# A change to a kernel

A Trainium2 kernel in raw Bass. Each change is traced through the code before it is run; then its result is given, and at the end why.

## The inputs

From the reference program:

~~~python
kernel_name = 'mk_decoder_postln_d1_seqx_r2_44c2c3'
~~~

The reference program's inputs, by name, type and shape:

~~~text
x: float32 [2, 1024, 512]
ctx_1024: float32 [2, 2048, 512]
L0_attn_Wq: float32 [512, 512]
L0_attn_bq: float32 [512]
L0_attn_Wk: float32 [512, 512]
L0_attn_bk: float32 [512]
L0_attn_Wv: float32 [512, 512]
L0_attn_bv: float32 [512]
L0_attn_Wo: float32 [512, 512]
L0_attn_bo: float32 [512]
L0_xattn_wq: float32 [512, 512]
L0_xattn_wk: float32 [512, 512]
L0_xattn_wv: float32 [512, 512]
L0_xattn_wo: float32 [512, 512]
L0_xattn_bo: float32 [512]
L0_ffn_router_w: float32 [512, 8]
L0_ffn_router_b: float32 [8]
L0_ffn_w1: float32 [8, 512, 1024]
L0_ffn_b1: float32 [8, 1024]
L0_ffn_w2: float32 [8, 1024, 512]
L0_ffn_b2: float32 [8, 512]
~~~

## The kernel

This version passes the check below. Parts that the changes do not touch are left out, as marked.

~~~python
import numpy as np
from contextlib import ExitStack
import concourse.bass as bass
from concourse import mybir
F32 = mybir.dt.float32
F32R = mybir.dt.float32r
I32 = mybir.dt.int32
U32 = mybir.dt.uint32
ALU = mybir.AluOpType
ACT = mybir.ActivationFunctionType
AX = mybir.AxisListType
P = 128
B, T, M, D = 2, 1024, 2048, 512
H, DH = 16, 32
HG = P // DH
NG = H // HG
NC = D // P
NT = T // P
NTOK = B * T
MT = M // P
HALF = 512
NH = T // HALF
E, F, TOPK = 8, 1024, 2
NF = F // P
CAP = -(-5 * NTOK * TOPK // (4 * E))
NS = CAP // P
SLOTS = E * CAP
TABLES = 4
SCALE = float(DH) ** -0.5
EPS = 1e-5
STK = 3 * DH
SHIFT = 2
RSQRT_MAGIC = 0x5F3759DF
class Engine:
    def __init__(self, handle, sem):
        self.handle, self.sem, self.count, self.queue, self.seen = handle, sem, 0, [], {}
    def wait(self, *tokens):
        for token in tokens:
            if token is None:
                continue
            sem, value = token
            if self.seen.get(id(sem), 0) < value:
                self.seen[id(sem)] = value
                self.queue.append((None, (sem, value), {}, None, 0))
    def quiet(self, fn, *args, **kw):
        self.queue.append((fn, args, kw, None, 0))
    def run(self, fn, *args, **kw):
        self.count += 1
        self.queue.append((fn, args, kw, self.sem, 1))
        return (self.sem, self.count)
    def then(self, fn, *args, **kw):
        if self.count:
            self.wait((self.sem, self.count))
        return self.run(fn, *args, **kw)
    def dma(self, stream, out, in_, **kw):
        stream.count += 16
        self.queue.append((self.handle.dma_start, (out, in_), kw, stream.sem, 16))
        return (stream.sem, stream.count)
    def indirect(self, stream, **kw):
        stream.count += 16
        self.queue.append((self.handle.indirect_dma_start, (), kw, stream.sem, 16))
        return (stream.sem, stream.count)
    def last(self):
        return (self.sem, self.count) if self.count else None
    def emit(self):
        for fn, args, kw, sem, by in self.queue:
            if fn is None:
                self.handle.wait_ge(*args)
            elif sem is None:
                fn(*args, **kw)
            else:
                fn(*args, **kw).then_inc(sem, by)
class Stream:
    def __init__(self, sem):
        self.sem, self.count = sem, 0
    def all(self):
        return (self.sem, self.count) if self.count else None
def program(nc, t):
    ctx = ExitStack()
    with ctx:
        def sem(name):
            return ctx.enter_context(nc.semaphore(name))
# ... lines 83 to 89 left out
        def stream(name):
            streams.append(Stream(sem(name)))
            return streams[-1]
        def streams_of(name, n):
            return [stream(f"{name}{i}") for i in range(n)]
        def sb(scope, name, shape, dt=F32):
            return scope.enter_context(nc.sbuf_tensor(name, shape, dt))
        V, S, G = nc.vector, nc.scalar, nc.gpsimd
        q_parts = nc.dram_tensor("q_parts", (B, H, 2, DH, T), F32).ap()
        k_parts = nc.dram_tensor("k_parts", (B, H, 2, DH, M), F32).ap()
        v_rows = nc.dram_tensor("v_rows", (B, NG, P, MT, P), F32).ap()
        one_row_parts = nc.dram_tensor("one_row_parts", (SHIFT, M), F32).ap()
        x1_rows = nc.dram_tensor("x1_rows", (NTOK, D), F32).ap()
        x2_rows = nc.dram_tensor("x2_rows", (NTOK + P, D), F32).ap()
        y_rows = nc.dram_tensor("y_rows", (NTOK + P, D), F32).ap()
        slot_tables = [nc.dram_tensor(f"slot_table{i}", (SLOTS + P, 2), F32).ap() for i in range(TABLES)]
        pairs = [ctx.enter_context(nc.psum_tensor(f"banks{2 * i}", [P, 2, HALF], F32)) for i in range(4)]
        bank_free = [None] * 8
        def bank(i):
            return pairs[i // 2][:, i % 2, :]
        def accumulate(out, operands, start=True, stop=True):
            for n, (lhsT, rhs) in enumerate(operands):
                first, last = start and n == 0, stop and n == len(operands) - 1
                issue = pe.run if n == len(operands) - 1 else pe.quiet
                done = issue(nc.tensor.matmul, out, lhsT, rhs, start=first, stop=last)
            return done
        identity = sb(ctx, "identity", [P, P])
        same_head = sb(ctx, "same_head", [P, P])
        head_of = sb(ctx, "head_of", [P, HG])
        earlier = sb(ctx, "earlier", [P, P])
        ones = sb(ctx, "ones", [P, P])
        expert_no = sb(ctx, "expert_no", [P, E])
        expert_base = sb(ctx, "expert_base", [P, E])
        router_bias = sb(ctx, "router_bias", [P, E])
        router_w = sb(ctx, "router_w", [P, NC, E])
        token_no = sb(ctx, "token_no", [P, B * NT])
        empty_row = sb(ctx, "empty_row", [P, 1])
        dump_slot = sb(ctx, "dump_slot", [P, 1])
        stats = sb(ctx, "stats", [P, 6])
        mean_var = sb(ctx, "mean_var", [P, NT, 2])
        rs_a, rs_b, rs_y = (sb(ctx, f"rsqrt_{n}", [P, NT]) for n in ("a", "b", "y"))
        const_in = stream("const_in")
        for tile, src in ((identity, t["identity"]), (same_head, t["same_head"]), (head_of, t["head_of"]),
                          (earlier, t["earlier"]), (ones, t["ones"]), (expert_no, t["expert_no"]),
                          (expert_base, t["expert_base"]), (token_no, t["token_no"]),
                          (dump_slot, t["dump_slot"]), (empty_row, t["empty_row"])):
            pool.dma(const_in, tile[:, :], src)
        pool.dma(const_in, router_bias[:, :], t["L0_ffn_router_b"].partition_broadcast(P))
        pool.dma(const_in, router_w[:, :, :], t["L0_ffn_router_w"].rearrange("(c p) e -> p c e", p=P))
        scratch_init = stream("scratch_init")
        for table in slot_tables:
            pool.dma(scratch_init, table, t["table_init"])
        pool.dma(scratch_init, x2_rows[NTOK:, :], t["zeros"])
        pool.dma(scratch_init, y_rows[NTOK:, :], t["zeros"])
        class Shelf:
            def __init__(self, at):
                self.at = at
            def __call__(self, name, shape, dt=F32):
                tensor = nc.alloc_sbuf_tensor_at(name, shape, dt, offset=self.at)
                size = 4 * int(np.prod(shape[1:]))
                self.at += -(-size // 32) * 32
                assert self.at <= nc.sbuf_top, name
                return tensor
        def rsqrt_of_variances(n):
            var, a, b, y = mean_var[:, 0:n, 1], rs_a[:, 0:n], rs_b[:, 0:n], rs_y[:, 0:n]
            dve.then(V.tensor_scalar, a, var, EPS, None, ALU.add)
            dve.then(V.tensor_scalar, y.bitcast(I32), a.bitcast(I32), 1, None, ALU.logical_shift_right)
            dve.then(V.tensor_scalar, y.bitcast(I32), y.bitcast(I32), -1.0, float(RSQRT_MAGIC), ALU.mult, ALU.add)
            dve.then(V.tensor_scalar, a, a, -0.5, None, ALU.mult)
            for _ in range(4):
                dve.then(V.tensor_tensor, b, y, y, ALU.mult)
                dve.then(V.tensor_tensor, b, b, a, ALU.mult)
                done = dve.then(V.scalar_tensor_tensor, y, b, 1.5, y, ALU.add, ALU.mult)
            return done
        def tile_statistics(row, n):
            dve.then(V.bn_stats, stats[:, :], row)
            return dve.then(V.bn_aggr, mean_var[:, n, :], stats[:, :])
        def normalise(out, row, n):
            return dve.run(V.tensor_scalar, out, row, mean_var[:, n, 0:1], rs_y[:, n:n + 1],
                           ALU.subtract, ALU.mult)
        def join(*extra):
            ends = [x.last() for x in engines] + [s.all() for s in streams] + list(extra)
            for engine in engines:
                engine.wait(*ends)
        HT = NT // NH
        b1c = sb(ctx, "b1c", [P, E, NF])
        table = sb(ctx, "table", [P, TABLES, E * NS, 2])
        tok = sb(ctx, "tok", [P, E * NS], U32)
        max4 = sb(ctx, "max4", [P, NT, HG, M // HALF])
        neg_max = sb(ctx, "neg_max", [P, NT, HG])
        max_hi = sb(ctx, "max_hi", [P, NT, HG], F32R)
        max_parts = sb(ctx, "max_parts", [P, NT, SHIFT, HG])
        TAIL_BYTES = 53504
        tail_base = (nc.sbuf_top - TAIL_BYTES) // 32 * 32
        loop_base = -(-nc.sbuf_base // 32) * 32
        put = Shelf(loop_base)
        NP = 4
        k_stack, q_stack = [put("k_stack0", [P, HG, M], F32R)], [put("q_stack0", [P, HG, T], F32R)]
        v_grp = [put(f"v_grp{i}", [P, MT, P]) for i in range(2)]
        probs = [put(f"probs{i}", [P, HG, HALF]) for i in range(NP)]
        shift_rows = put("shift_rows", [SHIFT * HG, T], F32R)
        context_base = put.at
        q_stack.append(put("q_stack1", [P, HG, T], F32R))
        k_stack.append(put("k_stack1", [P, HG, M], F32R))
        assert put.at <= tail_base
        put = Shelf(tail_base)
# ... lines 196 to 208 left out
        before = put("before", [P, HT + 1, E])
        slot_i = put("slot_i", [P, B * NT, TOPK], U32)
        entry = put("entry", [P, B * NT, TOPK, 2])
        put = Shelf(context_base)
        w_parts = {"k": [put(f"wk_{p}", [P, NC, D], F32R) for p in ("hi", "lo")],
# ... lines 214 to 241 left out
        def split(hi, lo, src, *ready):
            act.wait(*ready)
            rounded = act.run(S.activation, hi, src, ACT.Copy)
            dve.wait(rounded, *ready)
            return dve.run(V.tensor_tensor, lo, src, hi.bitcast(F32), ALU.subtract)
        def three_passes(left, right):
            return [(a, b_) for c in range(NC) for a, b_ in ((left[0][:, c], right[0][:, c]),
                                                             (left[0][:, c], right[1][:, c]),
                                                             (left[1][:, c], right[0][:, c]))]
        def columns(parts, cols):
            return [part[:, :, cols] for part in parts]
        def transpose_tile(i, row):
            for c in range(NC):
                issue = pe.run if c == NC - 1 else pe.quiet
                done = issue(nc.tensor.transpose, bank(i)[:, c * P:(c + 1) * P], row[:, c * P:(c + 1) * P],
                             identity[:, :])
            return done
        class Ring:
            def __init__(self, *banks):
                self.banks, self.turn = banks, 0
            def __call__(self):
                i = self.banks[self.turn % len(self.banks)]
                self.turn += 1
                pe.wait(bank_free[i])
                return i
        def together(main, beside, beside_units, first, last):
            done = 0
            for i, _ in enumerate(main):
                while done < min(beside_units, beside_units * (i + 1 - first) // (last - first)):
                    next(beside, None)
                    done += 1
            for _ in beside:
                pass
        def snapshot():
            return [x.last() for x in engines] + [s.all() for s in streams]
# ... lines 277 to 281 left out
        MCH = M // HALF
# ... lines 283 to 285 left out
        def load_chunk(m):
            if m < len(chunks):
                sp.wait(raw_free[m % 2])
                raw_ready[m] = sp.dma(raw_in[m % 2], raw[m % 2][:, :, :], chunks[m].rearrange("(c p) n -> p c n", p=P))
        def split_chunk(m, c):
            if m < len(chunks):
                hi, lo = src_parts[m % 2]
                chunk_ready[m] = raw_free[m % 2] = split(hi[:, c, :], lo[:, c, :], raw[m % 2][:, c, :],
                                                         raw_ready[m], chunk_used.get(m - 2))
        w_raw["k"] = raw[1]
        w_loaded, w_ready, w_used = {}, {}, {}
        def load_weight(name, src, tile, *free):
            sp.wait(*free)
            w_loaded[name] = sp.dma(w_in[name], tile[:, :, :], t[src].rearrange("(c p) n -> p c n", p=P))
        def split_weight(name, source, c):
            hi, lo = w_parts[name]
            w_ready[name] = split(hi[:, c, :], lo[:, c, :], source[:, c, :], w_loaded[name], w_used.get(name))
        load_chunk(0)
        load_weight("k", "wk_t", w_raw["k"])
# ... lines 305 to 310 left out
        tile_set = dve.run(V.memset, max_hi[:, :, :].bitcast(F32), 1.0)
        assert P * NT * HG == SHIFT * M
        ones_set = dve.run(V.memset, v_half[:, :, :, P:P + 1], 1.0)
        for c in range(NC):
# ... lines 315 to 323 left out
        def fetch_x(b, h):
            if b < B:
                sp.wait(x1_out[h].all(), x_used.get(h))
                loaded = sp.dma(x_in[h], x_nat[h][:, :, :], t["x"][b][h * HALF:(h + 1) * HALF, :]
                                .rearrange("(n p) d -> p n d", p=P))
                pool.wait(loaded, bias_ready)
                for k in range(HT):
                    x_ready[b, h] = pool.run(G.tensor_tensor, x_nat[h][:, k, :], x_nat[h][:, k, :],
                                             bias_rows["o"][:, :], ALU.add)
        sp.wait(tile_set)
        sp.dma(ones_out, one_row_parts.rearrange("r (p n) -> (r p) n", n=NT * HG),
               max_hi[:, :, :].rearrange("p n j -> p (n j)").bitcast(F32))
        fetch_x(0, 0)
        fetch_x(0, 1)
        parts_turn = 0
        def store_parts(i, done, dest):
            nonlocal parts_turn
            s = parts_turn % 2
            parts_turn += 1
            hi, lo = out_parts[s]
            bank_free[i] = stored = split(hi[:, :], lo[:, :], bank(i), done, part_out[s].all())
            sp.wait(stored)
            for part, tile in enumerate((hi, lo)):
                sp.dma(part_out[s], dest[:, part], tile[:, :].bitcast(F32))
# ... lines 348 to 352 left out
        def linear_attention_sums(b):
            for h in range(NH):
# ... lines 355 to 358 left out
                for n in range(HT):
                    x_tile = columns(src, slice(n * P, (n + 1) * P))
                    pe.wait(w_ready["k"])
                    i = main_bank()
# ... lines 363 to 369 left out
                    if m == 0 and n == 0:
                        for c in range(NC):
                            split_weight("v", w_raw["v"], c)
                    yield
                    pe.wait(w_ready["v"])
                    i = main_bank()
# ... lines 376 to 386 left out
                    split_chunk(m + 1, n)
                    yield
                for g in range(NG):
                    s = g % 2
                    pe.wait(w_ready["q"])
                    i = main_bank()
                    done = chunk_used[m] = accumulate(
                        bank(i), three_passes(columns(w_parts["q"], slice(g * P, (g + 1) * P)), src))
                    dve.wait(done, low_free[s])
                    below = dve.run(V.tensor_scalar, low[s][:, :], bank(i), bq_col[:, g:g + 1], 0.0, ALU.add, ALU.min)
                    act.wait(below)
                    act.run(S.activation, low[s][:, :], low[s][:, :], ACT.Exp)
                    above = bank_free[i] = act.run(S.activation, pre[s][:, :], bank(i), ACT.Relu,
                                                   bias=bq_col[:, g:g + 1])
                    dve.wait(above, q_used.get(h), w_ready["q"])
                    queries_ready[b, h] = low_free[s] = dve.run(V.tensor_tensor, q_t[:, g, h * HALF:(h + 1) * HALF],
                                                            pre[s][:, :], low[s][:, :], ALU.add)
                    yield
                    if g == 0:
                        pe.wait(keys_ready, ones_set)
                        for gg in range(NG):
# ... lines 408 to 412 left out
                            if h == 0:
                                bank_free[i] = dve.run(V.tensor_copy, kv_part[:, gg, :], bank(i)[:, 0:P + 1])
                            else:
                                bank_free[i] = dve.run(V.tensor_tensor, kv_part[:, gg, :], bank(i)[:, 0:P + 1],
                                                       kv_part[:, gg, :], ALU.add)
                        if h == NH - 1:
                            dve.wait(bank_free[i], kv_used[0], const_in.all())
                            for gg in range(NG):
                                dve.run(V.tensor_tensor, kv[:, gg, 0:P], kv_part[:, gg, 0:P], same_head[:, :], ALU.mult)
                                kv_ready[b] = dve.run(V.tensor_scalar, kv[:, gg, P:P + HG], head_of[:, :],
                                                      kv_part[:, gg, P:P + 1], None, ALU.mult)
                        if m == B * NH - 1:
                            load_weight("k", "xwk_t", xw_raw["k"], keys_used[0])
                            load_weight("v", "xwv_t", xw_raw["v"], keys_used[0])
                        yield
                    elif m == B * NH - 1:
                        for c in range(NC):
# ... lines 430 to 432 left out
        SUM_UNITS = NH * (2 * HT + NG + 1)
        def attention_rows(b):
            att_ready, att_used, att_t_ready, att_t_used = {}, {}, {}, [None]
            x1_ready, x1_t_ready = {}, {}
            def heads_of_tile(n):
                pe.wait(kv_ready[b], queries_ready[b, n // HT])
                dve.wait(att_used.get(n - 2))
                for pair in range(NG // 2):
                    i = side_bank()
# ... lines 442 to 445 left out
                    both = bank(i)[:, 0:2 * (P + HG)].rearrange("p (k w) -> p k w", k=2)
                    hs = slice(pair * 2 * HG, (pair + 1) * 2 * HG)
                    dve.wait(done)
                    dve.run(V.tensor_scalar, den[:, hs].rearrange("p (k h) -> p k h", k=2),
# ... lines 450 to 459 left out
            def transpose_heads(n):
                pe.wait(att_ready[n], const_in.all())
                i = side_bank()
                done = att_used[n] = transpose_tile(i, att[n % 2])
                act.wait(done, att_t_used[0])
                att_t_ready[n] = bank_free[i] = act.run(
                    S.activation, att_t[:, :, :].rearrange("p g n -> p (g n)"), bank(i), ACT.Copy)
            def project(n):
                rows = x_nat[n // HT][:, n % HT, :]
                pe.wait(att_t_ready[n], w_loaded["o"])
                i = side_bank()
                done = att_t_used[0] = accumulate(bank(i), [(att_t[:, g, :], wo[:, g, :]) for g in range(NG)])
                dve.wait(done, x_ready[b, n // HT])
                bank_free[i] = dve.run(V.tensor_tensor, rows, bank(i), rows, ALU.add)
                tile_statistics(rows, n % HT)
            def stage(n):
                if 2 <= n:
                    project(n - 2)
                if 1 <= n <= NT:
                    transpose_heads(n - 1)
                if n < NT:
                    heads_of_tile(n)
            def layernorm(h):
                dve.wait(rsqrt_of_variances(HT))
                for k in range(HT):
                    x1_ready[h] = normalise(x_nat[h][:, k, :], x_nat[h][:, k, :], k)
                sp.wait(x1_ready[h])
                first = b * T + h * HALF
                sp.dma(x1_out[h], x1_rows[first:first + HALF, :].rearrange("(n p) d -> p n d", p=P), x_nat[h][:, :, :])
            def transpose_x1(h, k):
                for k in (k, k + 1):
                    pe.wait(x1_ready[h])
                    i = side_bank()
                    done = x_used[h] = transpose_tile(i, x_nat[h][:, k, :])
                    act.wait(done, x1_t_used[0])
                    x1_t_ready[h] = bank_free[i] = act.run(S.activation, x1_t[:, :, k * P:(k + 1) * P],
                                                           bank(i).rearrange("p (c n) -> p c n", c=NC), ACT.Copy)
            def queries(h, g):
                pe.wait(x1_t_ready[h], w_loaded["xq"])
                i = side_bank()
                done = x1_t_used[0] = accumulate(bank(i), [(wxq[:, c, g * P:(g + 1) * P], x1_t[:, c, :])
                                                           for c in range(NC)])
                store_parts(i, done, q_parts[b, g * HG:(g + 1) * HG, :, :, h * HALF:(h + 1) * HALF])
            for n in range(HT + 2):
                stage(n)
                yield
            layernorm(0)
            stage(HT + 2)
            yield
            transpose_x1(0, 0)
            stage(HT + 3)
            yield
            transpose_x1(0, 2)
            fetch_x(b + 1, 0)
            stage(HT + 4)
            yield
            queries(0, 0)
            stage(HT + 5)
            yield
            layernorm(1)
            for g in range(1, NG):
                queries(0, g)
                yield
            for k in (0, 2):
                transpose_x1(1, k)
                yield
            fetch_x(b + 1, 1)
            for g in range(NG):
                queries(1, g)
                yield
        x1_t_used = [None]
        ROW_UNITS = NT + 2 + NG - 1 + 2 + NG
        def context(b):
            for mc in range(MCH):
# ... lines 534 to 537 left out
                for u in range(NG):
                    i = main_bank()
                    done = accumulate(bank(i), three_passes(columns(w_parts["k"], slice(u * P, (u + 1) * P)), src))
                    store_parts(i, done, k_parts[b, u * HG:(u + 1) * HG, :, :, mc * HALF:(mc + 1) * HALF])
                    yield
                    s = u % 2
                    i = main_bank()
                    done = chunk_used[m] = accumulate(
                        bank(i), three_passes(columns(src, slice(u * P, (u + 1) * P)), w_parts["v"]))
                    act.wait(done, v_out[s].all(), low_free[s])
                    copied = bank_free[i] = act.run(S.activation, pre[s][:, :], bank(i), ACT.Copy)
# ... lines 549 to 551 left out
                    split_chunk(m + 1, u)
                    yield
        CONTEXT_UNITS = MCH * 2 * NG
        assert HT == NC == NG == HALF // P
        for _ in linear_attention_sums(0):
# ... lines 557 to 561 left out
        if True:
            groups = [(b, g) for b in range(B) for g in range(NG)]
            KCH = M // HALF
# ... lines 565 to 571 left out
            def load_k(n, c, free=None):
                if n >= len(groups) or c >= KCH:
                    return
                b, g = groups[n]
                src = k_parts[b, g * HG:(g + 1) * HG, :, :, c * HALF:(c + 1) * HALF]
                dst = k_stack[n % 2][:, :, c * HALF:(c + 1) * HALF].bitcast(F32)
                sp.wait(free)
                sp.dma(k_in[n % 2][c], dst[0:2 * DH], src.rearrange("j l r m -> (l r) j m"))
                k_ready[n, c] = sp.dma(k_in[n % 2][c], dst[2 * DH:STK], src[:, 0].rearrange("j r m -> r j m"))
            def load_q(n, h, free=None):
                if n >= len(groups):
                    return
                b, g = groups[n]
                src = q_parts[b, g * HG:(g + 1) * HG, :, :, h * HALF:(h + 1) * HALF]
                dst = q_stack[n % 2][:, :, h * HALF:(h + 1) * HALF].bitcast(F32)
                sp.wait(free)
                sp.dma(q_in[n % 2][h], dst[0:DH], src[:, 0].rearrange("j r m -> r j m"))
                q_ready[n, h] = sp.dma(q_in[n % 2][h], dst[DH:STK], src.rearrange("j l r m -> (l r) j m"))
            def load_v(n, free=None):
                if n >= len(groups):
                    return
                b, g = groups[n]
                sp.wait(free)
                v_ready[n] = sp.dma(v_in[n % 2], v_grp[n % 2][:, :, :], v_rows[b, g])
            NUM, DEN = 6, 7
            next_score_bank, next_s_bank = Ring(0, 1, 2), Ring(3, 4, 5)
            def max_pass(n, ring):
                ks, qs = k_stack[n % 2], q_stack[n % 2]
                for mc in range(KCH):
                    pe.wait(k_ready[n, mc])
                    for nt in range(NT):
                        pe.wait(q_ready[n, nt * P // HALF])
                        for j in range(HG):
# ... lines 605 to 608 left out
                            bank_free[i] = dve.run(V.reduce_max, max4[:, nt, j, mc:mc + 1], bank(i), AX.X)
                            yield
            shift_taken = [None]
            PREPARE_UNITS = KCH * NT * HG + 2
            def prepare(n, ring):
                yield from max_pass(n, ring)
                dve.wait(shift_taken[0])
                dve.then(V.tensor_reduce, neg_max[:, :, :], max4[:, :, :, :], AX.X, ALU.max)
                dve.then(V.tensor_scalar, neg_max[:, :, :], neg_max[:, :, :], -1.0, None, ALU.mult)
                dve.then(V.tensor_copy, max_hi[:, :, :], neg_max[:, :, :])
                dve.then(V.tensor_copy, max_parts[:, :, 0, :], max_hi[:, :, :].bitcast(F32))
                parts_ready = dve.then(V.tensor_tensor, max_parts[:, :, 1, :], neg_max[:, :, :],
                                       max_hi[:, :, :].bitcast(F32), ALU.subtract)
                yield
                yield
                pe.wait(parts_ready)
                for h in range(NH):
                    i = ring()
                    for q in range(HALF // P):
                        nt = h * (HALF // P) + q
                        done = accumulate(bank(i)[0:SHIFT * HG, q * P:(q + 1) * P],
                                          [(max_parts[:, nt, :, :].rearrange("p l j -> p (l j)"), identity[:, :])])
                    act.wait(done, shift_in[(n - 1) % 2].all())
                    rows = bank_free[i] = act.run(S.activation, shift_rows[:, h * HALF:(h + 1) * HALF],
                                                  bank(i)[0:SHIFT * HG, :], ACT.Copy)
                shift_taken[0] = done
                sp.wait(rows, q_free[n % 2])
                for part in range(SHIFT):
                    shift_ready[n] = sp.dma(shift_in[n % 2], q_stack[n % 2][STK + part:STK + part + 1, :, :].bitcast(F32),
                                            shift_rows[part * HG:(part + 1) * HG, :].bitcast(F32))
# ... lines 639 to 643 left out
            def one_rows(n):
                for j in range(HG):
                    ones_ready[n] = sp.dma(ones_in, k_stack[n][STK:STK + SHIFT, j, :].bitcast(F32), one_row_parts)
            def first_group():
                load_q(0, 0)
                load_k(0, 0)
                for i, _ in enumerate(prepare(0, side_bank)):
                    if i == 0:
                        load_q(0, 1)
                        one_rows(0)
                    if i % (NT * HG) == NT:
                        load_k(0, 1 + i // (NT * HG))
                    yield
                load_v(0)
            sp.wait(*attention_end)
# ... lines 659 to 663 left out
            def fetch_rows(b, hh):
                ys = y_nat[hh]
                sp.wait(x2_out[hh].all(), rows_used.get(hh))
                y_ready = sp.dma(y_in[hh], ys[:, :, :], x1_rows[(b * NT + hh * HT) * P:(b * NT + (hh + 1) * HT) * P, :]
                                 .rearrange("(n p) d -> p n d", p=P))
                pool.wait(y_ready, xwo_ready)
                for k in range(HT):
                    rows_ready[b, hh] = pool.run(G.tensor_tensor, ys[:, k, :], ys[:, k, :], xbo_row[:, :], ALU.add)
            def project_rows(b, hh, chunks):
                ys = y_nat[hh]
                for k in range(HT):
# ... lines 675 to 682 left out
                    if NG - 1 in chunks:
                        tile_statistics(ys[:, k, :], k)
                    yield
            def rows_of(b, hh):
                ys = y_nat[hh]
                yield from project_rows(b, hh, [NG - 1])
                dve.wait(rsqrt_of_variances(HT))
                x2_ready = [normalise(ys[:, k, :], ys[:, k, :], k) for k in range(HT)]
                sp.wait(x2_ready[-1])
                first = (b * NT + hh * HT) * P
                for rows in (x2_rows, y_rows):
                    sp.dma(x2_out[hh], rows[first:first + HT * P, :].rearrange("(n p) d -> p n d", p=P), ys[:, :, :])
                yield
                x2_t_ready, x2_t_free = [None] * HT, [None] * HT
                def transpose_rows(k):
                    pe.wait(x2_ready[k])
                    i = next_s_bank()
                    for c in range(NC):
                        issue = pe.run if c == NC - 1 else pe.quiet
                        done = issue(nc.tensor.transpose, bank(i)[:, c * P:(c + 1) * P],
                                     ys[:, k, c * P:(c + 1) * P], identity[:, :])
                    rows_used[hh] = done
                    act.wait(done, x2_t_free[k - 2] if k >= 2 else None)
                    x2_t_ready[k] = bank_free[i] = act.run(
                        S.activation, x2_t[k % 2][:, :, :].rearrange("p c n -> p (c n)"), bank(i), ACT.Copy)
                def logits(k):
                    pe.wait(x2_t_ready[k])
                    i = next_s_bank()
                    x2_t_free[k] = done = accumulate(bank(i)[:, 0:E], [(x2_t[k % 2][:, c, :], router_w[:, c, :])
                                                                      for c in range(NC)])
                    dve.wait(done)
                    bank_free[i] = dve.run(V.tensor_tensor, lg[:, k, :], bank(i)[:, 0:E], router_bias[:, :], ALU.add)
                transpose_rows(0)
                transpose_rows(1)
                yield
                for k in range(HT):
                    logits(k)
                    if k + 2 < HT:
                        transpose_rows(k + 2)
                    yield
                def per_tile(x):
                    return x[:, :].unsqueeze(2).to_broadcast([P, HT, E])
                def per_expert(x):
                    return x[:, :].unsqueeze(1).to_broadcast([P, HT, E])
                def third(x, k):
                    return x[:, :, k:k + 1].to_broadcast([P, HT, E])
# ... lines 729 to 731 left out
                ex_ready = act.run(S.activation, ex8[:, :, :], lg[:, :, :], ACT.Exp)
                yield
                dve.wait(ex_ready)
                dve.then(V.reduce_sum, col["sum"][:, :], ex8[:, :, :], AX.X)
                dve.then(V.reciprocal, col["r"][:, :], col["sum"][:, :])
                dve.wait(dve.then(V.tensor_tensor, pr[:, :, :], ex8[:, :, :], per_tile(col["r"]), ALU.mult))
                for k in range(HT):
                    top_done = dve.run(V.max, top8[:, k, :], pr[:, k, :])
# ... lines 740 to 747 left out
                for k in range(HT):
                    before_ready = dve.then(V.tensor_tensor, before[:, k + 1, :], before[:, k, :], ms[:, k, :],
                                            ALU.add)
                yield
                pe.wait(before_ready)
                i = next_s_bank()
                for k in range(HT):
                    ranks_done = accumulate(bank(i)[:, k * E:(k + 1) * E],
                                            [(earlier[:, :], ms[:, k, :]), (ones[:, :], before[:, k, :])])
                rank = bank(i)[:, 0:HT * E].rearrange("p (n e) -> p n e", n=HT)
                dve.then(V.tensor_tensor, col["s"][:, :], top8[:, :, 0], top8[:, :, 1], ALU.add)
                dve.then(V.tensor_scalar, col["s"][:, :], col["s"][:, :], 1e-9, None, ALU.max)
                dve.then(V.reciprocal, col["r"][:, :], col["s"][:, :])
                dve.wait(ranks_done)
                dve.run(V.tensor_scalar, kp[:, :, :], rank, float(CAP), None, ALU.is_lt)
                bank_free[i] = dve.then(V.tensor_tensor, sv[:, :, :], rank, per_expert(expert_base), ALU.add)
                tiles = slice(b * NT + hh * HT, b * NT + (hh + 1) * HT)
                for k, oh in enumerate((oh0, oh1)):
                    dve.then(V.tensor_tensor, picked[:, :, :], oh[:, :, :], sv[:, :, :], ALU.mult)
                    dve.then(V.reduce_sum, col["slot"][:, :], picked[:, :, :], AX.X)
                    dve.then(V.tensor_tensor, picked[:, :, :], oh[:, :, :], kp[:, :, :], ALU.mult)
                    dve.then(V.reduce_sum, col["k"][:, :], picked[:, :, :], AX.X)
                    dve.then(V.tensor_scalar, col["slot"][:, :], col["slot"][:, :], dump_slot[:, :], None,
                             ALU.subtract)
                    dve.then(V.tensor_tensor, col["slot"][:, :], col["slot"][:, :], col["k"][:, :], ALU.mult)
                    dve.then(V.tensor_scalar, col["slot"][:, :], col["slot"][:, :], dump_slot[:, :], None, ALU.add)
                    dve.then(V.tensor_copy, slot_i[:, tiles, k], col["slot"][:, :])
                    dve.run(V.tensor_tensor, entry[:, tiles, k, 1], top8[:, :, k], col["r"][:, :], ALU.mult)
                    entry_ready = dve.run(V.tensor_copy, entry[:, tiles, k, 0], token_no[:, tiles])
                pool.wait(entry_ready, scratch_init.all())
                for n in range(tiles.start, tiles.stop):
                    for k in range(TOPK):
                        which = (n % 2) * TOPK + k
                        pool.wait(table_out[which].all())
                        pool.indirect(table_out[which], out=slot_tables[which],
                                      out_offset=bass.IndirectOffsetOnAxis(ap=slot_i[:, n, k:k + 1], axis=0),
                                      in_=entry[:, n, k, :], in_offset=None)
                yield
            sides = []
            def side():
                while sides:
                    try:
                        next(sides[0])
                        return
                    except StopIteration:
                        sides.pop(0)
            divisions = []
            PIECE = HALF // 8
            def divide(pieces):
                nonlocal divided
                for _ in range(min(pieces, len(divisions))):
                    copied, b, g, h, q = divisions.pop(0)
                    dve.wait(copied, heads_free.get((h, g)))
                    cols = slice(q * PIECE, (q + 1) * PIECE)
                    dve.run(V.reciprocal, den_c[:, cols], den_c[:, cols])
                    divided = heads_ready[h, g, q * PIECE // P] = dve.then(
                        V.tensor_tensor, heads_t[:, g, h * HALF + q * PIECE:h * HALF + (q + 1) * PIECE],
                        num_c[:, cols], den_c[:, cols], ALU.mult)
                    if q == HALF // PIECE - 1:
                        if g == NG - 2:
                            sides.append(project_rows(b, h, list(range(NG - 1))))
                        if g == NG - 1:
                            sides.append(rows_of(b, h))
            pending = []
            clock = 0
            def denominators(until):
                while pending and pending[0][0] <= until:
                    _, q, summed, mt, b, g, h = pending.pop(0)
                    pe.wait(summed)
                    if mt == 1:
                        pe.wait(bank_free[DEN])
                    for j in range(HG):
                        den_done = accumulate(bank(DEN)[j * DH:(j + 1) * DH, :],
                                              [(ones[:, 0:DH], probs[q][:, j, :])],
                                              start=mt == 1, stop=mt == MT - 1)
                    probs_free[q] = (den_done,)
                    if mt == MT - 1:
                        act.wait(den_done, divided)
                        bank_free[DEN] = copied = act.run(S.activation, den_c[:, :], bank(DEN), ACT.Copy)
                        divisions.extend((copied, b, g, h, q) for q in range(HALF // PIECE))
            divided = None
            for n, (b, g) in enumerate(groups):
                ks, qs, vs = k_stack[n % 2], q_stack[n % 2], v_grp[n % 2]
                ahead = prepare(n + 1, next_s_bank) if n + 1 < len(groups) else None
                todo = PREPARE_UNITS if ahead else 0
                steps = [(h, mt) for h in range(NH) for mt in range(MT)]
                FIRST, LAST = (0 if n else 4), 28
                issued = 0
                allowed = 0
                def maxima(count=1):
                    nonlocal issued, ahead
                    while ahead and count and issued < allowed:
                        next(ahead)
                        issued += 1
                        count -= 1
                    if ahead and issued == todo:
                        for _ in ahead:
                            pass
                        ahead = None
                def scores(h, mt, p, heads):
                    pe.wait(k_ready[n, mt * P // HALF], q_ready[n, h], shift_ready[n], ones_ready.get(n))
                    act.wait(*(probs_free[p] or ()))
                    for j in heads:
                        i = next_score_bank()
                        done = accumulate(bank(i), [(ks[0:STK + SHIFT, j, mt * P:(mt + 1) * P],
                                                     qs[0:STK + SHIFT, j, h * HALF:(h + 1) * HALF])])
                        act.wait(done)
                        exp_done = bank_free[i] = act.run(S.activation, probs[p][:, j, :], bank(i), ACT.Exp,
                                                          scale=SCALE)
                    maxima()
                    return p, exp_done, done
                def next_probs():
                    nonlocal probs_turn
                    probs_turn += 1
                    return (probs_turn - 1) % NP
                current = scores(*steps[0], next_probs(), range(HG))
                for s, (h, mt) in enumerate(steps):
                    p, exp_done, _ = current
                    denominators(clock)
                    maxima()
                    if ahead:
                        allowed = max(0, min(todo, -(-todo * (s + 1 - FIRST) // (LAST - FIRST))))
                    if n == 0 and s == 1:
                        for engine in (sp, act, dve, pool):
# ... lines 872 to 899 left out
                    if mt % 2 == 0:
                        even = p, num_done
                    else:
                        adder, handle = (dve, V) if n == len(groups) - 1 else (pool, G)
                        adder.wait(exp_done, even[1])
                        summed = adder.run(handle.tensor_tensor, probs[even[0]][:, :, :], probs[even[0]][:, :, :],
# ... lines 906 to 946 left out
        def fetch_w1(e):
            if e < E:
                sp.wait(raw_free.get(1))
                raw_ready[e, 1] = sp.dma(w1_in, w1_raw[:, :, :],
                                         t["L0_ffn_w1"][e].rearrange("(c p) f -> p c f", p=P))
        def fetch_w2(e):
            if e < E:
                sp.wait(raw_free.get(2))
                raw_ready[e, 2] = sp.dma(w2_in, w2_raw[:, :, :],
                                         t["L0_ffn_w2"][e].rearrange("(c p) d -> p c d", p=P))
        def split_w1(e, c, used):
            if e < E:
                dve.wait(used)
                split_ready[e, 1] = raw_free[1] = split(w1_hi[:, c, :], w1_lo[:, c, :], w1_raw[:, c, :],
                                                        used, raw_ready[e, 1])
        def split_w2(e, f, used):
            if e < E:
                dve.wait(used)
                split_ready[e, 2] = raw_free[2] = split(w2_hi[:, f:f + 2, :], w2_lo[:, f:f + 2, :],
                                                        w2_raw[:, f:f + 2, :], used, raw_ready[e, 2])
# ... lines 967 to 989 left out
        spare = table[:, 1, :, 0]
        dve.then(V.tensor_scalar, spare, number, 0.0, empty_row[:, :], ALU.is_equal, ALU.mult)
        dve.then(V.tensor_tensor, spare, spare, number, ALU.add)
        dve.then(V.tensor_scalar, spare, spare, -1.0, None, ALU.add)
# ... lines 994 to 997 left out
        def gather(e, i):
            if e < E:
                pool.wait(xg_free[i])
                xg_ready[e, i] = pool.indirect(
                    xg_in[i], out=xg[i][:, :], out_offset=None, in_=x2_rows,
                    in_offset=bass.IndirectOffsetOnAxis(ap=tok[:, e * NS + i:e * NS + i + 1], axis=0))
        next_t_bank, next_o_bank = Ring(4, 5), Ring(6, 7)
        xe_ready = {}
        def transposes(e, i, used):
# ... lines 1007 to 1010 left out
            for c in range(NC):
                issue = pe.run if c == NC - 1 else pe.quiet
                done = issue(nc.tensor.transpose, bank(k)[:, c * P:(c + 1) * P], xg[i][:, c * P:(c + 1) * P],
                             identity[:, :])
            xg_free[i] = done
            dve.wait(used)
            cols = slice(i * P, (i + 1) * P)
            xe_ready[e] = bank_free[k] = split(xe_hi[:, :, cols], xe_lo[:, :, cols],
                                               bank(k).rearrange("p (c n) -> p c n", c=NC), done, used)
        for i in range(NS):
# ... lines 1021 to 1031 left out
        HC = CAP // 2
        PARTS1 = ((w1_hi, xe_hi), (w1_hi, xe_lo), (w1_lo, xe_hi))
        PARTS2 = ((hid_hi, w2_hi), (hid_hi, w2_lo), (hid_lo, w2_hi))
        for e in range(E):
# ... lines 1036 to 1038 left out
            for f in range(NF):
# ... lines 1040 to 1042 left out
                for n, (w, x) in enumerate(terms):
                    for h in range(2):
                        last = n == len(terms) - 1
                        issue = pe.run if last and h else pe.quiet
                        done = issue(nc.tensor.matmul, pairs[pr_][:, h, 0:HC], w, x[:, h * HC:(h + 1) * HC],
                                     start=n == 0, stop=last)
                act.wait(done, hid_free[f % 2])
                hid_done = bank_free[2 * pr_] = bank_free[2 * pr_ + 1] = act.run(
                    S.activation, hid[f % 2][:, :].rearrange("p (h n) -> p h n", h=2), pairs[pr_][:, :, 0:HC],
                    ACT.Gelu, bias=b1c[:, e, f:f + 1])
                dve.wait(out_done_e)
                hid_ready = hid_free[f % 2] = split(hid_hi[:, f, :], hid_lo[:, f, :], hid[f % 2][:, :],
                                                    hid_done, out_done_e)
                if e and f < NF // 2:
                    split_w2(e, 2 * f, out_done_e)
            fetch_w2(e + 1)
            hidden_done = done
            pe.wait(split_ready[e, 2])
            for i in range(NS):
                transposes(e + 1, i, hidden_done)
                gather(e + 2, i)
                k = next_o_bank()
                if i == 0:
                    pe.wait(hid_ready)
                out_done_e = done = accumulate(bank(k), [(a[:, f, i * P:(i + 1) * P], w[:, f, :])
                                                         for f in range(NF) for a, w in PARTS2])
                s = eo_turn % 3
                eo_turn += 1
                dve.wait(done, b2_ready[e], eo_free[s])
                b2_free[e % 2] = bank_free[k] = dve.run(V.tensor_tensor, eo[s][:, :], bank(k), b2s[e % 2][:, :],
                                                        ALU.add)
                eo_ready = dve.then(V.tensor_scalar, eo[s][:, :], eo[s][:, :],
                                    weight[:, e * NS + i:e * NS + i + 1], None, ALU.mult)
                pool.wait(eo_ready, y_add.all())
                eo_free[s] = pool.indirect(
                    y_add, out=y_rows, in_=eo[s][:, :], in_offset=None, compute_op=ALU.add,
                    out_offset=bass.IndirectOffsetOnAxis(ap=tok[:, e * NS + i:e * NS + i + 1], axis=0))
                if i < NC:
                    split_w1(e + 1, i, hidden_done)
            fetch_w1(e + 2)
        added = y_add.all()
        join()
        with ExitStack() as scope:
            yf = Shelf(loop_base)("y_final", [P, B * NT, D])
            y_in2 = streams_of("yf_in", 4)
            Q4 = B * NT // 4
            for q in range(4):
                rows = y_rows[q * Q4 * P:(q + 1) * Q4 * P, :].rearrange("(n p) d -> p n d", p=P)
                sp.wait(added)
                sp.dma(y_in2[q], yf[:, q * Q4:(q + 1) * Q4, :], rows)
            out_flat = t["out"].rearrange("b s d -> (b s) d")
            for q in range(4):
                dve.wait(y_in2[q].all())
                for n in range(Q4):
                    dve.then(V.bn_stats, stats[:, :], yf[:, q * Q4 + n, :])
                    dve.then(V.bn_aggr, mean_var[:, n, :], stats[:, :])
                dve.wait(rsqrt_of_variances(Q4))
                for n in range(Q4):
                    done = normalise(yf[:, q * Q4 + n, :], yf[:, q * Q4 + n, :], n)
                act.wait(done)
                act.dma(out_done[q % 2], out_flat[q * Q4 * P:(q + 1) * Q4 * P, :].rearrange("(n p) d -> p n d", p=P),
                        yf[:, q * Q4:(q + 1) * Q4, :])
            act.wait(*[s.all() for s in streams])
        block = ctx.enter_context(nc.Block())
        @block.tensor
        def _(_eng):
            pe.emit()
        @block.vector
        def _(_eng):
            dve.emit()
        @block.scalar
        def _(_eng):
            act.emit()
        @block.gpsimd
        def _(_eng):
            pool.emit()
        @block.sync
        def _(_eng):
            sp.emit()
def kernel(**inputs):
    import concourse.bacc as _bacc
    from concourse.bass_utils import run_bass_kernel_spmd as _run
    arrays = {n: np.ascontiguousarray(inputs[n]) for n in (
        "x", "L0_attn_bk", "L0_attn_bv", "L0_attn_bo", "L0_xattn_bo", "L0_ffn_router_w",
        "L0_ffn_router_b", "L0_ffn_w1", "L0_ffn_w2", "L0_ffn_b2")}
    arrays["x_t"] = np.ascontiguousarray(np.transpose(inputs["x"], (0, 2, 1)))
    arrays["ctx_t"] = np.ascontiguousarray(np.transpose(inputs["ctx_1024"], (0, 2, 1)))
    arrays["bq_cols"] = np.ascontiguousarray(np.reshape(inputs["L0_attn_bq"], (NG, P)).transpose(1, 0))
    arrays["b1_cols"] = np.ascontiguousarray(np.reshape(inputs["L0_ffn_b1"], (E, NF, P)).transpose(2, 0, 1))
    for short, name in (("wq_t", "L0_attn_Wq"), ("wk_t", "L0_attn_Wk"), ("wv_t", "L0_attn_Wv"),
                        ("wo_t", "L0_attn_Wo"), ("xwq_t", "L0_xattn_wq"), ("xwk_t", "L0_xattn_wk"),
                        ("xwv_t", "L0_xattn_wv"), ("xwo_t", "L0_xattn_wo")):
        arrays[short] = np.ascontiguousarray(np.transpose(inputs[name], (1, 0)))
    lane, f32 = np.arange(P), np.float32
    arrays["identity"] = np.eye(P, dtype=f32)
# ... lines 1138 to 1142 left out
    arrays["expert_no"] = np.tile(np.arange(E, dtype=f32), (P, 1))
    arrays["expert_base"] = np.tile(np.arange(E, dtype=f32) * CAP, (P, 1))
    arrays["token_no"] = (np.arange(B * NT)[None, :] * P + lane[:, None] + 1).astype(f32)
    arrays["dump_slot"] = (SLOTS + lane[:, None]).astype(f32)
    arrays["empty_row"] = (NTOK + 1 + lane[:, None]).astype(f32)
# ... lines 1148 to 1150 left out
    for name, a in arrays.items():
        t[name] = nc.dram_tensor(f"in_{name}", a.shape, mybir.dt.from_np(a.dtype), kind="ExternalInput").ap()
        ins[f"in_{name}"] = a
    t["out"] = nc.dram_tensor("out_0", (B, T, D), F32, kind="ExternalOutput").ap()
# ... lines 1155 to 1158 left out
~~~

## The check

Each version is built for the chip and then run in the instruction-level simulator with its race detector on. The run must end, and the outputs must be finite and agree with the reference within bounds. A version can fail by a data race, a semaphore race, a deadlock, NaN or inf, wrong values, a read of memory that it has not written, or a refusal by the build. The simulator fills memory that was never written with NaN and refuses most reads of bytes that still belong to an earlier tile.

## Change 1, to the kernel above

~~~diff
--- before.py
+++ after.py
@@ -127,6 +127,8 @@
         dump_slot = sb(ctx, "dump_slot", [P, 1])
         stats = sb(ctx, "stats", [P, 6])
         mean_var = sb(ctx, "mean_var", [P, NT, 2])
+        stats4 = sb(ctx, "stats4", [P, B * NT // 4, 6])
+        neg_shift = sb(ctx, "neg_shift", [P, NT])
         rs_a, rs_b, rs_y = (sb(ctx, f"rsqrt_{n}", [P, NT]) for n in ("a", "b", "y"))
         const_in = stream("const_in")
         for tile, src in ((identity, t["identity"]), (same_head, t["same_head"]), (head_of, t["head_of"]),
@@ -150,13 +152,14 @@
                 self.at += -(-size // 32) * 32
                 assert self.at <= nc.sbuf_top, name
                 return tensor
-        def rsqrt_of_variances(n):
-            var, a, b, y = mean_var[:, 0:n, 1], rs_a[:, 0:n], rs_b[:, 0:n], rs_y[:, 0:n]
+        def rsqrt_of_variances(n, first=0):
+            cols = slice(first, first + n)
+            var, a, b, y = mean_var[:, cols, 1], rs_a[:, cols], rs_b[:, cols], rs_y[:, cols]
             dve.then(V.tensor_scalar, a, var, EPS, None, ALU.add)
             dve.then(V.tensor_scalar, y.bitcast(I32), a.bitcast(I32), 1, None, ALU.logical_shift_right)
             dve.then(V.tensor_scalar, y.bitcast(I32), y.bitcast(I32), -1.0, float(RSQRT_MAGIC), ALU.mult, ALU.add)
             dve.then(V.tensor_scalar, a, a, -0.5, None, ALU.mult)
-            for _ in range(4):
+            for _ in range(3):
                 dve.then(V.tensor_tensor, b, y, y, ALU.mult)
                 dve.then(V.tensor_tensor, b, b, a, ALU.mult)
                 done = dve.then(V.scalar_tensor_tensor, y, b, 1.5, y, ALU.add, ALU.mult)
@@ -782,7 +785,7 @@
                         pool.indirect(table_out[which], out=slot_tables[which],
                                       out_offset=bass.IndirectOffsetOnAxis(ap=slot_i[:, n, k:k + 1], axis=0),
                                       in_=entry[:, n, k, :], in_offset=None)
-                yield
+                    yield
             sides = []
             def side():
                 while sides:
@@ -831,7 +834,7 @@
                 ahead = prepare(n + 1, next_s_bank) if n + 1 < len(groups) else None
                 todo = PREPARE_UNITS if ahead else 0
                 steps = [(h, mt) for h in range(NH) for mt in range(MT)]
-                FIRST, LAST = (0 if n else 4), 28
+                FIRST, LAST = (0 if n else 4), 30
                 issued = 0
                 allowed = 0
                 def maxima(count=1):
@@ -1084,6 +1087,7 @@
         join()
         with ExitStack() as scope:
             yf = Shelf(loop_base)("y_final", [P, B * NT, D])
+            normalised = {}
             y_in2 = streams_of("yf_in", 4)
             Q4 = B * NT // 4
             for q in range(4):
@@ -1093,12 +1097,23 @@
             out_flat = t["out"].rearrange("b s d -> (b s) d")
             for q in range(4):
                 dve.wait(y_in2[q].all())
+                first = q % 2 * Q4
+                dve.wait(normalised.get(q - 2))
                 for n in range(Q4):
-                    dve.then(V.bn_stats, stats[:, :], yf[:, q * Q4 + n, :])
-                    dve.then(V.bn_aggr, mean_var[:, n, :], stats[:, :])
-                dve.wait(rsqrt_of_variances(Q4))
+                    done = dve.run(V.bn_stats, stats4[:, n, :], yf[:, q * Q4 + n, :])
+                dve.wait(done)
                 for n in range(Q4):
-                    done = normalise(yf[:, q * Q4 + n, :], yf[:, q * Q4 + n, :], n)
+                    dve.run(V.bn_aggr, mean_var[:, first + n, :], stats4[:, n, :])
+                rs_ready = rsqrt_of_variances(Q4, first)
+                dve.wait(rs_ready)
+                cols = slice(first, first + Q4)
+                act.wait(dve.run(V.scalar_tensor_tensor, neg_shift[:, cols], mean_var[:, cols, 0], -1.0,
+                                 rs_y[:, cols], ALU.mult, ALU.mult))
+                for n in range(Q4):
+                    row = yf[:, q * Q4 + n, :]
+                    normalised[q] = done = act.run(S.activation, row, row, ACT.Identity,
+                                                   bias=neg_shift[:, first + n:first + n + 1],
+                                                   scale=rs_y[:, first + n:first + n + 1])
                 act.wait(done)
                 act.dma(out_done[q % 2], out_flat[q * Q4 * P:(q + 1) * Q4 * P, :].rearrange("(n p) d -> p n d", p=P),
                         yf[:, q * Q4:(q + 1) * Q4, :])
~~~

### Trace

1. The diff, hunk by hunk.
- Constants: adds `stats4` [128, 4, 6] and `neg_shift` [128, 8] in SBUF ahead of `loop_base`.
- `rsqrt_of_variances(n, first=0)`: columns `first:first+n` of `mean_var`, `rs_a`, `rs_b`, `rs_y`; Newton steps 4 to 3.
- `rows_of`: the last `yield` moves into the loop over `n`, beside the indirect DMAs on `table_out`.
- `FIRST, LAST`: 28 becomes 30, pacing `prepare`.
- Final phase: a `normalised` dict; `bn_stats` into `stats4` with `run`; `bn_aggr` into columns 0-3 or 4-7; a new `scalar_tensor_tensor` into `neg_shift`; normalisation moves from the Vector engine to the Scalar engine as `ACT.Identity` with pointer bias and scale.

2. Space. `stats4` takes 96 bytes and `neg_shift` 32, so 128 in all. From `loop_base`: `k_stack0` 32768, `q_stack0` 16384, `v_grp` 16384, `probs` 32768, `shift_rows` 4096, `q_stack1` 16384, `k_stack1` 32768, giving 151552. Visible constants, rounded to 32 bytes each: identity, same_head, earlier, ones 2048; head_of 32; expert_no, expert_base, router_bias 96; router_w 128; token_no 64; empty_row and dump_slot 64; stats 32; mean_var 64; three rsqrt tiles 96; b1c 256; table 1280 (CAP = 640, NS = 5); tok 160; max4 512; neg_max 128; max_hi 128; max_parts 256. The sum is 5344. The Trainium skill's SBUF page gives about 208 KiB usable, 212992 bytes. Minus the tail, `tail_base` is a little under 159488. Before: 5344 + 151552 = 156896. After: 157024, leaving about 2,300 under `assert put.at <= tail_base`. The shelf at `context_base` is partly left out, so its own total cannot be formed; a growth of 128 bytes leaves only a small doubt there.

3. Three Newton steps: enough? The magic seed is off by about 3.4%. One step gives about 1.8e-3, two about 5e-6, three about 4e-11, below fp32 rounding. The seed arithmetic in fp32 rounds an integer near 1.6e9 by at most some 64 units in the last bits, negligible against 3.4%. The form is unchanged: `a` holds -0.5·var, and `y = (b + 1.5)·y`. Closed by the arithmetic. Earlier callers pass `HT` = 4 and first = 0, so they read the same columns as before.

4. The moved `yield`. For tiles 0-3, after the two `pool.indirect` calls of each n, control returns to the caller, four times instead of once. Could foreign work slip between and damage a source? The DMA reads `slot_i[:, n, k]` and `entry[:, n, k, :]`, indexed by the global tile n in 0..15, which no other `rows_of` rewrites. The pool queue got `pool.wait(entry_ready, scratch_init.all())` ahead of tile 0, and later pool instructions stay behind it in that queue. Each scatter also waits `table_out[which].all()`, evaluated at the call. No PSUM bank is held: `bank_free[i]` for the rank bank is set before the first new yield.

5. Could the three extra units push the next generator too late? `sides` is a FIFO, so `rows_of(0, 1)` still follows `rows_of(0, 0)` and the shared `col`, `pr`, `before` tiles see the same order. The reuse of `heads_t` by batch 1 needs `heads_free` recorded first. `project_rows(0, 1, [0, 1, 2])` is appended when g = 2 finishes, a whole group before batch 1 begins, and the g = 3 column is rewritten only at group 7. The places that call `side`, the `fetch_rows` calls and the final drain are left out; a fixed-step `fetch_rows(1, 1)` recorded before the delayed transposes would be a hazard, but no printed line shows it.

6. `LAST` = 30. `PREPARE_UNITS` = 4·8·4 + 2 = 130. For n = 1: s = 0 allows ceil(130/30) = 5, s = 14 allows 65, s = 29 allows 130. For n = 0: s = 3 allows 0, s = 4 allows 5, s = 29 allows 130. The group has 32 steps, so steps 29-31 can still issue the remainder. The required rate falls from 5.42 to 5 per step for n = 0 and from 4.64 to 4.33 afterwards, so the calls of `maxima` that kept pace before still do so. Does later work break an order? `k_ready[n + 1, mc]` is read later, never earlier, than its load. The shift rows are stored after `sp.wait(rows, q_free[n % 2])`, and `scores` of the next group waits `shift_ready[n]`. The remaining `maxima` calls are left out; nothing shown makes the remainder miss.

7. Final phase, q = 0. The Vector queue waits `y_in2[0]`, then four `bn_stats` write `stats4[:, 0..3, :]`, disjoint 24-byte pieces. `dve.wait(done)` names the fourth count; Vector is strict FIFO on one counting semaphore, so all four have landed. Four `bn_aggr` write `mean_var[:, 0..3, :]`. The first `dve.then` in the rsqrt waits the latest count, which covers all four. The Vector page warns that its drain is no data fence; each read here has a semaphore wait instead.

8. `neg_shift`: `dve.wait(rs_ready)` precedes it. The operands are out, in0 = mean, scalar -1.0, in1 = `rs_y`, ops mult, mult: -mean·rstd. All are [128, 4] in SBUF from partition 0, so the quadrants match. `act.wait(...)` takes this token, and its higher count also covers `rs_y`. The ScalarE page gives `func(scale * in + bias)` with [128, 1] pointer operands, so Identity yields rstd·x - mean·rstd, the right value. The row was loaded by a DMA that Vector waited on, and Scalar waits on Vector, so the chain reaches the in-place write after `bn_stats` has read it.

9. q = 1 uses columns 4-7 of 8: `mean_var`, `rs_*` and `neg_shift` all have NT = 8 columns. Scalar may still read columns 0-3 from q = 0; bytes are disjoint. `stats4` is rewritten from index 0, but its q = 0 readers were waited for by the rsqrt chain. q = 2 returns to columns 0-3: does anything hold it back from Scalar's reads of `rs_y` and `neg_shift`? `dve.wait(normalised.get(q - 2))` names the fourth activation of q = 0. The multiply's read of `mean_var[:, 0:4, 0]` in q = 0 is covered by q = 1's `then` waits. q = 3 waits on q = 1 likewise.

10. Output store. `act.wait(done)` now names Scalar's own count after the fourth activation, and `act.dma` follows. Scalar is FIFO with completion increments, so all four rows have landed. The last `act.wait` over all streams ends the program. Could a cycle form? Vector q = 2 waits Scalar q = 0, which waits only Vector q = 0: no cycle. Before the phase, `join()` orders previous users of `mean_var` and `rs_y`.

11. Weighing. No fault follows from the printed lines. The riskiest new access is the q = 2 rewrite of `rs_y` and `neg_shift` under Scalar's pointer reads, and `dve.wait(normalised.get(q - 2))` closes it. Remaining doubt lies in the unseen callers of `side` and `maxima` and the unseen shelves. The expected result is that the version passes.

Verdict before the run: it passes the check (chance of passing: 84 in 100).

### Result

The version passed the check.

## Why change 1 passed

A near version read memory that it had not written, or went out of bounds:

~~~text
RuntimeError: Attempt to read data for sbuf tensor y_final_155 (id: 136) accessed memory that's potentially conflicting with
  - stats4 (line 96, 
~~~

From that version to this one:

~~~diff
--- before.py
+++ after.py
@@ -128,4 +128,6 @@
         stats = sb(ctx, "stats", [P, 6])
         mean_var = sb(ctx, "mean_var", [P, NT, 2])
+        stats4 = sb(ctx, "stats4", [P, B * NT // 4, 6])
+        neg_shift = sb(ctx, "neg_shift", [P, NT])
         rs_a, rs_b, rs_y = (sb(ctx, f"rsqrt_{n}", [P, NT]) for n in ("a", "b", "y"))
         const_in = stream("const_in")
@@ -833,5 +835,5 @@
                 todo = PREPARE_UNITS if ahead else 0
                 steps = [(h, mt) for h in range(NH) for mt in range(MT)]
-                FIRST, LAST = (0 if n else 4), 28
+                FIRST, LAST = (0 if n else 4), 30
                 issued = 0
                 allowed = 0
@@ -1086,5 +1088,5 @@
         with ExitStack() as scope:
             yf = Shelf(loop_base)("y_final", [P, B * NT, D])
-            stats4, neg_shift, normalised = sb(ctx, "stats4", [P, B * NT // 4, 6]), sb(ctx, "neg_shift", [P, NT]), {}
+            normalised = {}
             y_in2 = streams_of("yf_in", 4)
             Q4 = B * NT // 4
~~~

The new tiles could most easily have broken on where they are allocated. `loop_base = -(-nc.sbuf_base // 32) * 32` is read once, and every `Shelf` places tensors by `alloc_sbuf_tensor_at(..., offset=self.at)` from such a fixed address. The final phase starts again there with `yf = Shelf(loop_base)("y_final", [P, B * NT, D])`, 32768 bytes per partition.

In this version `stats4` and `neg_shift` are made beside `stats`, before `loop_base` is computed, so the base lies above them.

The near version called `sb(ctx, "stats4", ...)` after `yf` existed. The message says a read of `y_final` touches memory that potentially conflicts with `stats4`. So the ordinary allocator had given out bytes that the shelf already used, likely right at `loop_base`. The `bn_stats` output would then land in rows of `y_final` still to be read. The rule, that explicit-offset tensors do not reserve space against a later `sb`, comes from the code and the message, not from a skill page.

The pass also rests on `dve.wait(normalised.get(q - 2))`, which holds the rewrite of `rs_y` and `neg_shift` behind the Scalar engine's reads. No run without it is shown.

On a chip. No chip run of this version is shown, and a pass in the simulator leaves that open.

The trace in hindsight. The forecast was right. Steps 7 to 10 decided the cross-engine order of the new final phase, and step 2 the space: 5344 + 151552 + 128 = 157024, about 2,300 below `tail_base`, recounts correctly over the printed tiles. Step 1 noted the tiles stand "ahead of `loop_base`", but no step asked what that placement prevents, which is the near version's fault; step 11 named only the q = 2 rewrite as riskiest. Steps 2, 5 and 6 leaned in part on left-out lines: the other shelves, and the callers of `side` and `maxima`. The pass settles those doubts for the check: the shelves fit, and the later `LAST` and the extra yields break nothing it detects.

To carry over. When a change adds a tensor to a kernel that also places tensors at explicit offsets from a saved base, check that the new allocation comes before the base is read; one made afterwards can share bytes with the shelf.
